# A change to a kernel

A Trainium2 kernel in raw Bass. Each change is traced through the code before it is run; then its result is given, and at the end why.

## The inputs

The reference program's inputs, by name, type and shape:

~~~text
x: float32 [8, 256, 512]
ctx_512: float32 [8, 256, 128]
L0_attn_w_in: float32 [2048, 512]
L0_attn_w_out: float32 [512, 1024]
L0_attn_conv_w: float32 [1024, 1, 4]
L0_attn_conv_b: float32 [1024]
L0_attn_D: float32 [1024]
L0_xattn_Wq: float32 [512, 512]
L0_xattn_Wkv_expand: float32 [1024, 128]
L0_xattn_Wout: float32 [512, 512]
L0_ffn_W_router: float32 [512, 8]
L0_ffn_We_gate: float32 [8, 512, 352]
L0_ffn_We_up: float32 [8, 512, 352]
L0_ffn_We_down: float32 [8, 352, 512]
L0_ffn_Ws_gate: float32 [512, 704]
L0_ffn_Ws_up: float32 [512, 704]
L0_ffn_Ws_down: float32 [704, 512]
~~~

## The kernel

This version passes the check below. Parts that the changes do not touch are left out, as marked.

~~~python
from contextlib import ExitStack
import concourse.bass as bass
from concourse import mybir
F32 = mybir.dt.float32
F32R = mybir.dt.float32r
BF16 = mybir.dt.bfloat16
I32 = mybir.dt.int32
U32 = mybir.dt.uint32
ALU = mybir.AluOpType
ACT = mybir.ActivationFunctionType
AX_X = mybir.AxisListType.X
P = 128
B, S, D = 8, 256, 512
T = B * S
GT = 512
GROUPS = T // GT
GB = GT // S
# ... lines 18 to 23 left out
def three_pass(pe, out, a_hi, a_lo, b_hi, b_lo, first, last):
    pe.matmul(out, a_hi, b_lo, start=first, stop=False)
    pe.matmul(out, a_lo, b_hi, start=False, stop=False)
    return pe.matmul(out, a_hi, b_hi, start=False, stop=last)
# ... lines 28 to 60 left out
def gated_conv(nc, x_t, x_tok, w_in, w_out, conv_w, conv_b, gain, x1_dram, arena, cross, x1, ln, ident,
               xt_next, ctx_t, ctx_next, c_hi, c_lo, split_dram, rounded, own_b):
    with ExitStack() as ctx:
        def sb(name, shape, dt=F32):
            return ctx.enter_context(nc.sbuf_tensor(name, shape, dt))
        def sem(name):
            return ctx.enter_context(nc.semaphore(name))
# ... lines 68 to 133 left out
        def stack_ahead(queue, stack, r, tile):
            for h in range(HC):
                queue.dma_start(stack[r * HD:(r + 1) * HD, :, h].bitcast(F32), tile[h * HD:(h + 1) * HD, :, 0:S].bitcast(F32))\
# ... lines 137 to 149 left out
        def _(sp):
# ... lines 151 to 175 left out
            def store_ahead(kind, tile):
                for u in range(2):
                    sp.dma_start(split_dram[1, u, kind].rearrange("p (c t) -> p c t", c=DC // 2).bitcast(F32),
                                 tile[:, 2 * u:2 * u + 2, S:2 * S].bitcast(F32)).then_inc(ahead_stored, 16)
# ... lines 180 to 235 left out
        def _(act):
            act.preload_act_table_set("silu_and_others")
            def split_x(g):
                act.wait_ge(x_loaded, 16 * g)
                act.wait_ge(proj_done, JC * g)
                act.activation(x_hi[:], x_raw[:], ACT.Copy).then_inc(x_hi_done, 1)
            def h_round(g, j):
# ... lines 243 to 245 left out
                act.activation(h_hi[:, j], hf[:, j % 2], ACT.Copy).then_inc(h_hi_done, 1)
            def split_w(u):
                act.wait_ge(w_loaded[u % 2], 16 * ((u + 1) // 2))
                act.activation(w_unit(u, True), w_raw[:, u % 2], ACT.Copy).then_inc(w_hi_done, 1)
            act.sem_inc(gate_free, BANKS)
            for c in range(DC):
                act.wait_ge(chunk_loaded[c], 32)
                act.activation(wi_hi[:, 0, c].rearrange("p s m -> p (s m)"), w_raw[:, 0, c * 2 * P:(c + 1) * 2 * P], ACT.Copy)
                act.activation(x_hi[:, c], x_raw[:, c], ACT.Copy).then_inc(x_hi_done, 1)
# ... lines 255 to 257 left out
            def group(g):
                for j in range(JC):
# ... lines 260 to 267 left out
                    if isinstance(g, int) and g == LAST:
                        if j == 2:
                            act.wait_ge(consts_loaded, 48 + 32)
                            act.activation(c_hi[:].rearrange("p b t -> p (b t)"), ctx_next[:], ACT.Copy)\
# ... lines 272 to 287 left out
            for n, (kind, c) in enumerate(AHEAD):
                act.wait_ge(ahead_ready, n + 1)
                act.activation(ahead_hi(kind, c), ahead_bank(n), ACT.Copy).then_inc(ahead_hi_done, 1)
# ... lines 291 to 293 left out
        def _(dve):
# ... lines 295 to 304 left out
            def conv(g):
                for j in range(JC):
# ... lines 307 to 313 left out
                    for s in range(1, TAPS):
                        if s > 1:
                            dve.wait_ge(tap_step, (TAPS - 2) * (JC * g + j) + s - 1)
                        ins = dve.scalar_tensor_tensor(xc[:, j % 2, :, s:S], xi[:, :, 0:S - s],
                                                       taps[:, j, TAPS - 1 - s:TAPS - s], xc[:, j % 2, :, s:S],
# ... lines 319 to 349 left out
        def _(pe):
            def project(g):
                pe.wait_ge(x_lo_done, g)
                for j in range(JC):
# ... lines 354 to 358 left out
                    for side, c in order:
# ... lines 360 to 363 left out
                        mm = three_pass(pe, ps_proj[:, j % 2, side], wi_hi[:, j, c, side], wi_lo[:, j, c, side],
                                        x_hi[:, c], x_lo[:, c], c == 0, c == DC - 1)
                    mm.then_inc(proj_done, 1)
            def output(g, first, end):
                pe.wait_ge(w_lo_done, W_UNITS)
                pe.wait_ge(out_free, TILES * g)
                for j in range(first, end):
                    pe.wait_ge(h_lo_done, JC * g + j + 1)
                    for t in range(TILES):
                        mm = three_pass(pe, ps_out[:, t], h_hi[:, j, t * P:(t + 1) * P], h_lo[:, j, t * P:(t + 1) * P],
# ... lines 374 to 376 left out
            def ahead(n, kind, c):
# ... lines 378 to 382 left out
                cols = slice(c * P, (c + 1) * P)
                if kind == "k":
# ... lines 385 to 387 left out
                    mm = three_pass(pe, to, cross.kv_hi[:, 0, cols], cross.kv_lo[:, 0, cols],
                                    c_hi[:].rearrange("p b t -> p (b t)"), c_lo[:].rearrange("p b t -> p (b t)"),
                                    True, True)
                if kind == "x":
# ... lines 392 to 394 left out
                    for t in range(TILES):
                        mm = pe.transpose(to[:, t * P:(t + 1) * P], xt_next[:, t, cols], ident[:])
                if kind == "q":
# ... lines 398 to 400 left out
                    for j in range(DC):
                        mm = three_pass(pe, to, cross.q_hi[:, j, cols], cross.q_lo[:, j, cols], x_hi[:, j], x_lo[:, j],
# ... lines 403 to 428 left out
def cross_attention(nc, x1_dram, ctx_t, weights, x2_dram, left_ln, ident, xt, c_raw, res, ln, spare, c_hi, c_lo, split_dram,
                    rounded, own_a, own_b, ws_gate_up):
    with ExitStack() as ctx:
        def sb(name, shape, dt=F32):
            return ctx.enter_context(nc.sbuf_tensor("b_" + name, shape, dt))
        def sem(name):
            return ctx.enter_context(nc.semaphore("b_" + name))
        def pair(name):
            return [sem(name + "_even"), sem(name + "_odd")]
        wq_hi, wq_lo, wkv_hi, wkv_lo = weights.q_hi, weights.q_lo, weights.kv_hi, weights.kv_lo
        wo_hi, wo_lo = weights.o_hi, weights.o_lo
        UH = HEADS // 2
        UC = DC // 2
        BT = S // P
# ... lines 443 to 445 left out
        KH, KL, QH, QL = range(4)
# ... lines 447 to 449 left out
        x_hi = sb("x_hi", [P, DC, S], F32R)
        x_lo = sb("x_lo", [P, DC, S], F32R)
        split = spare[:, 0:16 * S].rearrange("p (u s c t) -> p u s c t", u=2, s=4, c=UC)
        a_hi = spare[:, 16 * S:20 * S].rearrange("p (c t) -> p c t", c=DC)
        a_lo = spare[:, 20 * S:24 * S].rearrange("p (c t) -> p c t", c=DC)
        sk, sq = ((r[:, 0:2 * UH * S].rearrange("p (u i t) -> p u i t", u=2, i=UH),
                   sb(name, [P, 2, UH, S], F32R)[:]) for name, r in (("sk", rounded[1]), ("sq", rounded[0])))
# ... lines 457 to 459 left out
        m_split = sb("m_split", [HD + UH, 2, S], F32R)
        m_hi, m_lo = m_split[0:UH], m_split[HD:HD + UH]
        pt = sb("pt", [P, HEADS, 3 * P])
        rinv = own_a[:, 2 * UH * S:2 * UH * S + S]
        r_hi = sb("r_hi", [P, S], F32R)
        r_lo = sb("r_lo", [P, S], F32R)
        a_raw = sb("a_raw", [P, DC, S])
        left_bias = sb("left_bias", [P, TILES])
        bln = Moments(sb, "x2", BT)
        ps_pj = ctx.enter_context(nc.psum_tensor("b_ps_pj", [P, 2, 512], F32))
# ... lines 470 to 478 left out
        xkq_hi_done = sem("xkq_hi_done")
        xkq_lo_done = sem("xkq_lo_done")
        split_stored = sem("split_stored")
        stack_loaded = pair("stack_loaded")
        v_ready = sem("v_ready")
        v_done = sem("v_done")
        s_ready = sem("s_ready")
        max_done = sem("max_done")
        m_ready = sem("m_ready")
        m_hi_done = sem("m_hi_done")
        m_lo_done = sem("m_lo_done")
        m_loaded = sem("m_loaded")
        e_ready = sem("e_ready")
        exp_done = sem("exp_done")
        cut_done = sem("cut_done")
        sums_o_ready = sem("sums_o_ready")
        rinv_lo_done = sem("rinv_lo_done")
        r_hi_o_kept = sem("r_hi_o_kept")
        spread_ready = sem("spread_ready")
        a_raw_done = sem("a_raw_done")
        a_hi_done = sem("a_hi_done")
        a_lo_done = sem("a_lo_done")
        out_ready = sem("out_ready")
        out_added = sem("out_added")
        ln_step = sem("ln_step")
        var_done = sem("var_done")
# ... lines 505 to 510 stand in the diff
        def real(b):
            return 0 <= b < B
        def half(tile, b):
            return tile[:, BT * (b % GB):BT * (b % GB) + BT]
        def rows_of(dram, b):
            return dram[b // GB][:, BT * (b % GB):BT * (b % GB) + BT]
        def projected(t):
            return {-1: GB, 0: B}.get(t, t + 2)
        def x_count(b, u):
            return 6 * (b - GB) + u + 1
        def k_count(b, u):
            return 6 * (b - GB) + 3 + 2 * u
        def q_count(b, u):
            return 6 * (b - GB) + 4 + 2 * u
        def split_count(b, u):
            return 32 * (2 * (b - GB) + u + 1)
        def sums_count(b):
            return 3 * b + 1
        def o_count(b, u):
            return 3 * b + 2 + u
        def inverse_count(b):
            return 2 * b + 1
        def inverse_lo_count(b):
            return 2 * b + 2
        def r_hi_count(b):
            return 1 + 3 * b + 1
        def o_kept_count(b, u):
# ... lines 538 to 543 stand in the diff
            def store_k(b, u):
                sp.wait_ge(xkq_lo_done, k_count(b, u))
                sp.wait_ge(stack_loaded[u], 96 * (b - 2))
                sp.dma_start(split_dram[b % 2, u, KH:KL + 1].rearrange("s p n -> p s n").bitcast(F32),
                             split[:, u, KH:KL + 1].rearrange("p s c t -> p s (c t)").bitcast(F32))\
                    .then_inc(split_stored, 16)
            def store_q(b, u):
                sp.wait_ge(xkq_lo_done, q_count(b, u))
                sp.dma_start(split_dram[b % 2, u, QH:QL + 1].rearrange("s p n -> p s n").bitcast(F32),
                             split[:, u, QH:QL + 1].rearrange("p s c t -> p s (c t)").bitcast(F32))\
                    .then_inc(split_stored, 16)
            def load_stack(b, u):
                if b >= GB:
                    sp.wait_ge(split_stored, split_count(b, max(u, int(b == GB))))
                    sp.wait_ge(e_ready, order(b - 2, u, UH - 1) + 1)
                for into, parts in ((sk, (KH, KL, KH)), (sq, (QL, QH, QH))):
                    for r, s in enumerate(parts):
                        sp.dma_start(into[b % 2][r * HD:(r + 1) * HD, u].rearrange("p (c h) t -> p c h t", c=UC).bitcast(F32),
                                     split_dram[b % 2, u, s].rearrange("(h r) (c t) -> r c h t", h=HC, c=UC).bitcast(F32))\
# ... lines 563 to 568 stand in the diff
                sp.wait_ge(xkq_ready, x_count(b - 2, 1))
                if b // GB == LAST:
                    sp.wait_ge(normed_stored, 16)
                sp.dma_start(half(xt, b), rows_of(x1_dram, b)).then_inc(inputs_loaded[b % 2], 16)
                sp.wait_ge(c_lo_done, b - 2 - GB + 1)
                sp.dma_start(c_raw[:, (b % 2) * S:(b % 2 + 1) * S],
                             ctx_t[b // GB][:, (b % 2) * S:(b % 2 + 1) * S]).then_inc(inputs_loaded[b % 2], 16)
            def load_res(b):
                if b >= GB:
                    sp.wait_ge(normed_stored, 16 + 16 * (b - 1))
                    sp.wait_ge(out_added, 2 * (b - 1))
                sp.dma_start(half(res, b), rows_of(x1_dram, b)).then_inc(res_loaded, 16)
            for u in range(2):
                load_stack(1, u)
            for t in range(FIRST_T, END_T):
                b = projected(t)
                if 0 <= t - 2 < NORMED:
                    sp.wait_ge(normed_done, TILES + BT * (t - 2) + BT)
                    sp.dma_start(rows_of(x2_dram, t - 2), half(res, t - 2)).then_inc(normed_stored, 16)
                if t == 1:
                    sp.wait_ge(normed_stored, 16)
                    load_res(0)
                    load_res(1)
                if real(t):
                    load_peaks(t, 1)
                if real(b + 2):
# ... lines 595 to 597 left out
                if real(b):
                    store_k(b, 0)
                    store_q(b, 0)
                if real(t + 2) and t >= 0:
                    load_stack(t + 2, 0)
                if real(b):
                    store_k(b, 1)
                if t >= 0 and real(t + 1):
                    load_peaks(t + 1, 0)
                if real(b):
# ... lines 608 to 613 left out
                if real(t + 2) and t >= 0:
# ... lines 615 to 618 left out
            sp.wait_ge(e_ready, order(B - 2, 1, UH - 1) + 1)
# ... lines 620 to 625 left out
        def _(pool):
            def context(b):
                pool.wait_ge(c_hi_done, b - GB + 1)
                pool.tensor_tensor(c_lo[:, b % 2], c_raw[:, (b % 2) * S:(b % 2 + 1) * S], c_hi[:, b % 2].bitcast(F32),
# ... lines 630 to 636 left out
            def rest(b, u):
                pool.wait_ge(a_hi_done, 2 * b + u + 1)
                cs = slice(UC * u, UC * u + UC)
# ... lines 640 to 659 left out
            for t in range(0, B):
                if real(projected(t)):
# ... lines 662 to 665 left out
                        if t == 0 and u == 0 and i == 7:
                            pool.wait_ge(var_done, 1)
                            pool.tensor_tensor(left_ln.rstd[:], left_ln.var[:], left_ln.power[:], ALU.pow)\
                                .then_inc(rstd_done, 1)
                        if t and u == 0 and i in (3, 4):
                            rest(t - 1, i - 3)
                if 0 <= t - 1 < NORMED:
                    pool.wait_ge(var_done, 1 + t)
                    pool.tensor_tensor(bln.rstd[:], bln.var[:], bln.power[:], ALU.pow).then_inc(rstd_done, 1)
        @block.scalar
        def _(act):
            act.preload_act_table_set("exp_and_others")
            def context(b):
                if b >= 2 * GB:
                    act.wait_ge(inputs_loaded[b % 2], 32 * (b // 2 - 1))
                act.wait_ge(v_ready, 2 * (b - 2) + 2)
                act.activation(c_hi[:, b % 2], c_raw[:, (b % 2) * S:(b % 2 + 1) * S], ACT.Copy).then_inc(c_hi_done, 1)
            def turned(b, u):
                act.wait_ge(xkq_ready, x_count(b, u))
                if b > GB:
                    act.wait_ge(xkq_ready, q_count(b - 1, 1))
                act.activation(x_hi[:, UC * u:UC * u + UC].rearrange("p c t -> p (c t)"), ps_pj[:, u], ACT.Copy)\
                    .then_inc(xkq_hi_done, 1)
            def keys(b, u):
# ... lines 690 to 696 stand in the diff
            def peaks(b, u):
                act.wait_ge(m_ready, 2 * b + u + 1)
                if b:
                    act.wait_ge(m_loaded, 32 * (2 * (b - 1) + u + 1))
                act.activation(m_hi[:, u], ps_o[0:UH, 1 - u, 0:S], ACT.Copy).then_inc(m_hi_done, 1)
            def values(b, k):
                act.wait_ge(v_ready, 2 * b + k + 1)
                if b >= 2:
                    act.wait_ge(sums_o_ready, o_count(b - 2, 1))
                act.activation(v[:, b % 2, k], ps_pj[:, k], ACT.Copy).then_inc(v_done, 1)
            def exponent(b, u, i):
                act.wait_ge(e_ready, order(b, u, i) + 1)
                if b and u == 0 and i == 0:
                    act.wait_ge(sums_o_ready, o_count(b - 1, 1))
                act.activation(pt[:, UH * u + i], ps_x[:, i % 2, 0:3 * P], ACT.Exp, scale=SCALE).then_inc(exp_done, 1)
            def fill(t, u, i):
                b = projected(t)
                if u == 0:
                    if real(b):
                        if i == 0:
                            context(b)
                            turned(b, 0)
                        if i == 1:
                            turned(b, 1)
                        if i == 2:
                            keys(b, 0)
                        if i == 4:
                            queries(b, 0)
                else:
                    if real(b):
                        if i == 0:
# ... lines 728 to 738 stand in the diff
                    act.wait_ge(spread_ready, 2 * b)
                act.activation(r_hi[:], rinv[:], ACT.Copy).then_inc(r_hi_o_kept, 1)
                for u in range(2):
                    act.wait_ge(sums_o_ready, o_count(b, u))
                    if b:
                        act.wait_ge(a_lo_done, 2 * (b - 1) + u + 1)
                    act.activation(a_raw[:, UC * u:UC * u + UC].rearrange("p c t -> p (c t)"), ps_o[:, u], ACT.Copy)\
                        .then_inc(r_hi_o_kept, 1)
            def attended(b, u):
                act.wait_ge(a_raw_done, 2 * b + u + 1)
                if b:
                    act.wait_ge(out_ready, 2 * b)
                cs = slice(UC * u, UC * u + UC)
                act.activation(a_hi[:, cs], a_raw[:, cs], ACT.Copy).then_inc(a_hi_done, 1)
            values(0, 0)
            values(0, 1)
            context(GB)
            turned(GB, 0)
            turned(GB, 1)
            keys(GB, 0)
            queries(GB, 0)
# ... lines 760 to 765 stand in the diff
                for u in range(2):
# ... lines 767 to 773 stand in the diff
                        if t >= 1 and u == 0 and i in (2, 3):
                            attended(t - 1, i - 2)
                        if t == 0 and u == 1 and 3 <= i < 3 + TILES:
                            if i == 3:
                                act.wait_ge(ln_step, TILES + 7)
                            k = i - 3
                            act.activation(res[:, k], res[:, k], ACT.Identity, scale=left_ln.rstd[:, k:k + 1],
                                           bias=left_bias[:, k:k + 1]).then_inc(normed_done, 1)
                keep(t)
            for u in range(2):
                attended(B - 1, u)
        @block.vector
        def _(dve):
            def turned(b, u):
                dve.wait_ge(xkq_hi_done, x_count(b, u))
                cs = slice(UC * u, UC * u + UC)
                dve.tensor_tensor(x_lo[:, cs].rearrange("p c t -> p (c t)"), ps_pj[:, u],
# ... lines 791 to 797 stand in the diff
                dve.wait_ge(xkq_hi_done, q_count(b, u))
                dve.tensor_tensor(split[:, u, QL].rearrange("p c t -> p (c t)"), ps_pj[:, 1],
                                  split[:, u, QH].rearrange("p c t -> p (c t)").bitcast(F32), ALU.subtract)\
                    .then_inc(xkq_lo_done, 1)
            def peaks(b, u):
                dve.wait_ge(m_hi_done, 2 * b + u + 1)
                dve.tensor_tensor(m_lo[:, u], ps_o[0:UH, 1 - u, 0:S], m_hi[:, u].bitcast(F32), ALU.subtract)\
                    .then_inc(m_lo_done, 1)
            def maxima(b, u, i):
                n = order(b, u, i)
                if n >= 2:
                    dve.wait_ge(max_done, n - 1)
                dve.wait_ge(s_ready, n + 1)
                for k, cols in ((0, slice(0, P)), (1, slice(P, 3 * P))):
                    ins = dve.tensor_tensor_reduce(dump[:, n % 2, cols], ps_s[:, n % 2, cols], mask[:, cols],
                                                   -1.0, 3e38, ALU.add, ALU.min, peak[:, u, k, i:i + 1])
                ins.then_inc(max_done, 1)
            def add(b, k):
                if k == 0:
                    dve.wait_ge(res_loaded, 16 * max(b + 1, GB))
                dve.wait_ge(out_ready, 2 * b + k + 1)
                r = half(res, b)[:, k]
                dve.tensor_tensor(r, ps_pj[:, 0], r, ALU.add).then_inc(out_added, 1)
            def norm_step(b, k):
# ... lines 822 to 830 left out
            def invert(b):
                dve.wait_ge(sums_o_ready, sums_count(b))
                dve.reciprocal(rinv, ps_x[:, 0, 0:S]).then_inc(rinv_lo_done, 1)
                dve.wait_ge(r_hi_o_kept, r_hi_count(b))
                dve.tensor_tensor(r_lo[:], rinv[:], r_hi[:].bitcast(F32), ALU.subtract).then_inc(rinv_lo_done, 1)
            def normalize(b, u):
                dve.wait_ge(spread_ready, 2 * b + u + 1)
                a = a_raw[:, UC * u:UC * u + UC].rearrange("p c t -> p (c t)")
                dve.tensor_tensor(a, ps_o[:, u], a, ALU.mult).then_inc(a_raw_done, 1)
            def fill(t, u, i):
                b, o = projected(t), t - 1
                if u == 0:
                    if i < BT and 0 <= t - 2 < NORMED:
                        normed(t - 2, i)
                    if real(b):
                        if i < 2:
                            turned(b, i)
                        if i == 3:
                            keys(b, 0)
                        if i == 5:
                            queries(b, 0)
                    if i == 7 and real(o):
                        add(o, 0)
                else:
                    if real(b):
                        if i == 1:
                            keys(b, 1)
                        if i == 5:
                            queries(b, 1)
                    if real(o):
                        if i == 2:
                            norm_step(o, 0)
                        if i == 3:
                            add(o, 1)
                        if i >= 4:
                            norm_step(o, i - 3)
            dve.wait_ge(consts, 3)
            for i in range(UH):
                maxima(0, 0, i)
# ... lines 870 to 876 stand in the diff
                if i == 0:
# ... lines 878 to 886 stand in the diff
                        if real(t + 1):
                            maxima(t + 1, u, i)
# ... lines 889 to 895 stand in the diff
                        if t == 0 and u == 0 and i < TILES + 3:
                            moments_step(dve, res, left_ln, i, ln_step, 0, var_done)
                        if t == 0 and u == 1 and i == 2:
                            dve.wait_ge(rstd_done, 1)
                            dve.scalar_tensor_tensor(left_bias[:], left_ln.mean[:], -1.0, left_ln.rstd[:], ALU.mult,
                                                     ALU.mult).then_inc(ln_step, 1)
                invert(t)
            for u in range(2):
                normalize(B - 1, u)
            for u in range(2):
                dve.wait_ge(a_hi_done, 2 * (B - 1) + u + 1)
                cs = slice(UC * u, UC * u + UC)
                dve.tensor_tensor(a_lo[:, cs], a_raw[:, cs], a_hi[:, cs].bitcast(F32), ALU.subtract).then_inc(a_lo_done, 1)
            for k in range(BT):
                dve.bn_stats(ln.stats[:, k], res[:, k])
            for k in range(BT):
                add(B - 1, k)
                dve.wait_ge(out_added, 2 * (B - 1) + k + 1)
                dve.bn_stats(ln.stats[:, BT + k], res[:, BT + k])
        @block.tensor
        def _(pe):
            def turn(b, u):
                pe.wait_ge(v_done, 2 * (b - 2) + u + 1)
                if u == 0 and b >= 2 * GB:
                    pe.wait_ge(inputs_loaded[b % 2], 32 * (b // 2 - 1))
                for c in range(UC):
                    for k in range(BT):
                        mm = pe.transpose(ps_pj[:, u, c * S + k * P:c * S + (k + 1) * P],
                                          half(xt, b)[:, k, (UC * u + c) * P:(UC * u + c + 1) * P], ident[:])
                mm.then_inc(xkq_ready, 1)
            def keys(b, u):
                if u == 0:
# ... lines 928 to 944 stand in the diff
                                    x_hi[:, j], x_lo[:, j], j == 0, j == DC - 1)
                if c % UC == UC - 1:
                    mm.then_inc(xkq_ready, 1)
            def value(b, k):
# ... lines 949 to 955 stand in the diff
                    if real(p):
                        pe.wait_ge(xkq_lo_done, q_count(p, 1))
                    else:
                        pe.wait_ge(v_done, 2 * t + 2)
                rows = slice(k * P, (k + 1) * P)
                three_pass(pe, ps_pj[:, k], c_hi[:, b % 2, rows], c_lo[:, b % 2, rows], wkv_hi[:, 1], wkv_lo[:, 1],
                           True, True).then_inc(v_ready, 1)
            def out(b, k, part):
                t = b + 1
                pe.wait_ge(a_lo_done, 2 * b + part + 1)
                if part == 0:
                    if k == 1:
                        pe.wait_ge(out_added, 2 * b + 1)
                    elif real(t + 2):
                        pe.wait_ge(xkq_lo_done, k_count(t + 2, 0))
                    elif t < B:
                        pe.wait_ge(v_done, 2 * t + 1)
                    else:
                        pe.wait_ge(out_added, 2 * b)
                rows = slice(k * P, (k + 1) * P)
                for c in range(UC * part, UC * part + UC):
                    mm = three_pass(pe, ps_pj[:, 0], a_hi[:, c, rows], a_lo[:, c, rows], wo_hi[:, c], wo_lo[:, c],
                                    c == 0, c == DC - 1)
                if part == 1:
# ... lines 980 to 991 left out
            def peaks(b, u):
                pe.wait_ge(max_done, order(b, u, UH - 1) + 1)
                t = b if u == 1 else b - 1
                if t >= 1:
                    pe.wait_ge(a_raw_done, 2 * (t - 1) + (1 if u == 1 else 2))
                for r in range(BT):
                    mm = pe.transpose(ps_o[0:UH, 1 - u, r * P:(r + 1) * P], peak[:, u, r], ident[:])
                mm.then_inc(m_ready, 1)
            def below_peak(b, u, i):
# ... lines 1001 to 1009 left out
                for r in range(BT):
                    mm = pe.matmul(ps_x[:, i % 2, 2 * r * P:(2 + r) * P], k[:, r * P:(r + 1) * P], q[:, r * P:S],
                                   start=True, stop=True)
                mm.then_inc(e_ready, 1)
            def attend(b):
                pe.wait_ge(exp_done, HEADS * (b + 1) - 1)
                for c in range(DC):
                    pe.wait_ge(cut_done, HEADS * b + HC * (c + 1))
                    for r in range(BT):
                        for h in range(HC):
                            mm = pe.matmul(ps_x[h * HD:(h + 1) * HD, 0, r * P:S], pick[:, c],
# ... lines 1021 to 1024 left out
                for c in range(DC):
                    if c == 0:
                        pe.wait_ge(m_lo_done, 2 * b + 2)
                    if c == UC and real(b + 1):
                        pe.wait_ge(m_lo_done, 2 * b + 3)
                    if c % UC == 0 and b:
                        pe.wait_ge(a_raw_done, 2 * (b - 1) + c // UC + 1)
                    for r in range(BT):
                        for h in range(HC):
                            head = HC * c + h
                            mm = pe.matmul(ps_o[h * HD:(h + 1) * HD, c // UC, c % UC * S + r * P:(c % UC + 1) * S],
                                           v[:, b % 2, r, head * HD:(head + 1) * HD], pt[:, head, 2 * r * P:(2 + r) * P],
                                           start=r == 0, stop=r == BT - 1)
                    if c % UC == UC - 1:
                        mm.then_inc(sums_o_ready, 1)
            def spread_out(b):
# ... lines 1041 to 1043 left out
                for u in range(2):
                    pe.wait_ge(r_hi_o_kept, o_kept_count(b, u))
                    for c in range(UC):
                        to = ps_o[:, u, c * S:(c + 1) * S]
                        pe.matmul(to, spread[:, UC * u + c], r_lo[:], start=True, stop=False)
                        mm = pe.matmul(to, spread[:, UC * u + c], r_hi[:], start=False, stop=True)
                    mm.then_inc(spread_ready, 1)
            def fill(t, u, i):
                b, o = projected(t), t - 1
                if u == 0:
                    if real(b):
                        if i == 0:
                            turn(b, 0)
                            turn(b, 1)
                        if i == 2:
                            keys(b, 0)
                        if i in (3, 4):
                            query(b, i - 3)
                    if real(o) and i in (5, 6):
                        out(o, 0, i - 5)
                else:
                    if real(b):
                        if i == 0:
                            keys(b, 1)
                        if i in (3, 4):
# ... lines 1069 to 1076 stand in the diff
                    value(0, i)
# ... lines 1078 to 1094 stand in the diff
                        if real(t + 1):
                            scores(t + 1, u, i)
# ... lines 1097 to 1103 stand in the diff
                        fill(t, u, i)
                attend(t)
            spread_out(B - 1)
            for k in range(BT):
                for part in range(2):
                    out(B - 1, k, part)
E_N = 8
DE = 352
DS = 704
E_UNITS = (P, P, DE - 2 * P)
S_UNITS = DS // P + 1
HALF = DS - (S_UNITS - 1) * P
S_ROWS = [slice(0, P)] * (S_UNITS - 1) + [slice(P - HALF, P)]
SLOTS = 256
BLOCKS = SLOTS // P
PAIRS = 2 * T // SLOTS
SINGLES = E_N - 1
E_TILES = PAIRS + SINGLES
SPAN = 3
NB = BLOCKS * PAIRS + SINGLES + 1
NT = T // P
F16 = mybir.dt.float16
class Routing:
    def __init__(self, sb):
# ... lines 1128 to 1132 left out
class Shared:
# ... lines 1134 to 1180 left out
    def x_round(self, act, n, c):
        act.wait_ge(self.x_ready, DC * n + c + 1)
        act.activation(self.x_hi[:, c], self.ps_x[:, c % 2], ACT.Copy).then_inc(self.x_hi_done, 1)
# ... lines 1184 to 1187 left out
    def hidden(self, pe, n, u, x_done=None, w_done=None):
        pe.wait_ge(self.h_done, self.U * n + max(0, u - 1))
        for s, column in ((0, u * P), (1, DS + HALF + u * P)):
# ... lines 1191 to 1193 left out
            for c in range(DC):
# ... lines 1195 to 1198 left out
                mm = three_pass(pe, self.ps_h[:, u % 2, s], self.gu_hi[:, c, at], self.gu_lo[:, c, at],
                                self.x_hi[:, c], self.x_lo[:, c], c == 0, c == DC - 1)
        mm.then_inc(self.h_ready, 1)
    def gate(self, act, n, u):
# ... lines 1203 to 1209 left out
        act.activation(self.h_hi[rows, u], self.hf[rows, u % 2], ACT.Copy).then_inc(self.h_hi_done, 1)
# ... lines 1211 to 1224 left out
    def down(self, pe, n, t):
        pe.wait_ge(self.out_free, TILES * n + t + 1)
        for u, rows in enumerate(S_ROWS):
            pe.wait_ge(self.h_lo_done, self.U * n + u + 1)
            mm = three_pass(pe, self.ps_out[:, t % 2], self.h_hi[rows, u, t * P:(t + 1) * P],
# ... lines 1230 to 1235 left out
def route(nc, x2_dram, w_router, sums, ln, ident, shared, w_gate_up, w_down, we_gate_up, we_down, raw, xg, x2_rows,
          kept, x_next, x_other, lg_t, rt):
    with ExitStack() as ctx:
        def sb(name, shape, dt=F32):
            return ctx.enter_context(nc.sbuf_tensor("r_" + name, shape, dt))
        def sem(name):
            return ctx.enter_context(nc.semaphore("r_" + name))
        xt = (x_next[:], x_other)
        before = sb("before", [P, P])
# ... lines 1245 to 1331 left out
        def _(sp):
            def load(g):
                sp.dma_start(xt[g % 2], x2_dram[g]).then_inc(loaded[g % 2], 16)
            def load_part(k):
                if k >= 2:
                    sp.wait_ge(part_lo_done, k - 1)
                _, _, rows, cols, src = parts[k]
                dst = w_part[rows, k % 2, 0:cols]
                if cols == 2 * D:
# ... lines 1341 to 1357 left out
        def _(pool):
# ... lines 1359 to 1392 left out
            for k, (hi, lo, rows, cols, _) in enumerate(parts):
# ... lines 1394 to 1396 left out
                pool.tensor_tensor(lo, w_part[rows, k % 2, 0:cols], hi.bitcast(F32), ALU.subtract).then_inc(part_lo_done, 1)
# ... lines 1398 to 1403 left out
        def _(act):
            act.preload_act_table_set("exp_and_others")
            def split_part(k):
                hi, _, rows, cols, _ = parts[k]
                act.wait_ge(part_loaded[k % 2], 16 * (k // 2))
                act.activation(hi, w_part[rows, k % 2, 0:cols], ACT.Copy).then_inc(part_hi_done, 1)
            for g in range(GROUPS):
                for c in range(DC):
# ... lines 1412 to 1414 left out
                    if g == 0 and c == 1:
                        act.wait_ge(w_loaded, 16)
                        act.wait_ge(consts, 1)
                        act.activation(w_hi_lo[:, :, 0:E_N], w_raw[:], ACT.Copy).then_inc(w_hi_done, 1)
                    if g and c == 1:
                        act.wait_ge(lg_chunk, DC * g)
                        act.activation(lg_t[:, (g - 1) * GT:g * GT], ps_l[0:2 * E_N, (g - 1) % 2], ACT.Copy).then_inc(lg_read, 1)
# ... lines 1422 to 1424 left out
            act.activation(lg_t[:, LAST * GT:T], ps_l[0:2 * E_N, LAST % 2], ACT.Copy).then_inc(lg_read, 1)
# ... lines 1426 to 1608 left out
def experts(nc, x2_rows, w_gate_up, w_down, y_dram, ident, raw, xg, x2_first, x2_next, y, spare, y_stored, rt):
    with ExitStack() as ctx:
        def sb(name, shape, dt=F32):
            return ctx.enter_context(nc.sbuf_tensor("e_" + name, shape, dt))
        def sem(name):
            return ctx.enter_context(nc.semaphore("e_" + name))
# ... lines 1615 to 1623 left out
        index = sb("index", [P, BLOCKS], I32)
# ... lines 1625 to 1728 left out
        def _(pool):
# ... lines 1730 to 1732 left out
            def gather(m, k):
                if exists(m, k):
# ... lines 1735 to 1737 left out
                    pool.tensor_copy(index[:, 0:n], rt.token_of[:, at(blocks(m, k), n)]).then_inc(indexed, 1)
                    pool.wait_ge(indexed, number(m, k))
                    pool.tensor_tensor(carrier[:], carrier[:], carrier[:], ALU.add).then_inc(carried, 1)
                    for b in range(n):
                        pool.indirect_dma_start(xg[:, b], None, x2_rows,
                                                bass.IndirectOffsetOnAxis(ap=index[:, b:b + 1], axis=0)).then_inc(x_gathered, 16)
# ... lines 1744 to 1749 left out
        def _(act):
            act.preload_act_table_set("silu_and_others")
            def split_x(m, k):
                if exists(m, k):
                    done = count(m, k, HALVES, 1)
                    if small(k):
                        act.wait_ge(x_ready, done + 1)
                        act.activation(x_hi[:, k % 2, :, 0:P], ps_x[:].rearrange("p a c n -> p (a c) n")[:, :, 0:P], ACT.Copy)\
                            .then_inc(x_hi_done, 1)
                    else:
                        for a in range(HALVES):
                            act.wait_ge(x_ready, done + a + 1)
                            act.activation(x_hi[:, k % 2, a * HC2:(a + 1) * HC2], ps_x[:, a], ACT.Copy).then_inc(x_hi_done, 1)
            def split_gate_up(m, k, c):
                if exists(m, k):
                    if not is_tile(m, k, 0):
                        act.wait_ge(gu_loaded[c], 16 * number(m, k))
                    act.activation(gu_hi[:, k % 2, c], gu_raw[:, c], ACT.Copy).then_inc(gu_hi_done, 1)
            def split_down(m, k, units=slice(0, U)):
# ... lines 1769 to 1771 left out
                act.activation(dn_hi[:, units], dn_raw[k % 2][:, units], ACT.Copy).then_inc(dn_hi_done, 1)
# ... lines 1773 to 1776 left out
            def round_hidden(m, k, u):
                n = E_UNITS[u]
                act.wait_ge(h_done, count(m, k, U, 1) + u + 1)
                act.activation(h_hi[0:n, u], hf[0:n, u], ACT.Copy).then_inc(h_hi_done, 1)
            def output(m, k):
                act.wait_ge(y_ready, count(m, k, BLOCKS, 1) + 2)
                act.wait_ge(y_stored, 16 * number(m, k))
                act.activation(y[:, 1], ps_y[:, 1], ACT.Copy).then_inc(y_read, 1)
# ... lines 1785 to 1806 left out
            def small_tile(m, k):
# ... lines 1808 to 1815 left out
                act.activation(small_hi[:, 0:2], ps_t[:, 0:2], ACT.Copy)
                act.activation(small_hi[0:last, 2], ps_t[0:last, 2], ACT.Copy).then_inc(h_hi_done, 1)
# ... lines 1818 to 1920 left out
        def _(pe):
            def turn(m, k):
                if exists(m, k):
# ... lines 1924 to 1927 left out
                    for a in range(HALVES):
                        for c in range(HC2):
                            for b in range(n):
                                cols = slice((a * HC2 + c) * P, (a * HC2 + c + 1) * P)
                                mm = pe.transpose(ps_x[:, a, c, b * P:(b + 1) * P], xg[:, b, cols], ident[:])
# ... lines 1933 to 1940 left out
            def hidden(m, k, u, sides=(0, 1)):
                n, p = E_UNITS[u], k % 2
                for s in sides:
                    cols = slice(s * DE + u * P, s * DE + u * P + n)
                    for c in range(DC):
                        if u == 0 and s == 0:
                            wait_inputs(m, k, c)
                        mm = three_pass(pe, ps_h[0:n, u, s], gu_hi[:, p, c, cols], gu_lo[:, p, c, cols],
# ... lines 1949 to 1951 left out
            def small_hidden(m, k, s):
                p = k % 2
                cols = slice(s * DE, (s + 1) * DE)
                for c in range(DC):
                    if s == 0:
                        wait_inputs(m, k, c)
                    mm = three_pass(pe, bank(s), x_hi[:, p, c, 0:P], x_lo[:, p, c, 0:P],
                                    gu_hi[:, p, c, cols], gu_lo[:, p, c, cols], c == 0, c == DC - 1)
# ... lines 1960 to 1965 left out
            def small_down(m, k):
# ... lines 1967 to 1969 left out
                for u, n in enumerate(E_UNITS):
                    mm = three_pass(pe, ps_y[:, 0], small_hi[0:n, u], small_lo[0:n, u], dn_hi[0:n, u], dn_lo[0:n, u],
                                    u == 0, u == U - 1)
                mm.then_inc(y_ready, 1)
            def down(m, k, b, units):
                for u in units:
# ... lines 1976 to 1981 left out
                    mm = three_pass(pe, ps_y[:, b], h_hi[0:n, u, b * P:(b + 1) * P], h_lo[0:n, u, b * P:(b + 1) * P],
# ... lines 1983 to 2017 left out
def combine(nc, x2_tiles, y_dram, out_tiles, ident, shared, kept, xt, y_stored, own_b, rt):
    with ExitStack() as ctx:
        def sb(name, shape, dt=F32):
            return ctx.enter_context(nc.sbuf_tensor("c_" + name, shape, dt))
        def sem(name):
            return ctx.enter_context(nc.semaphore("c_" + name))
# ... lines 2024 to 2026 left out
        index = sb("index", [P, 2, TILES], I32)
# ... lines 2028 to 2078 left out
        def _(pool):
            def gather(n, into, done):
# ... lines 2081 to 2087 left out
                pool.tensor_copy(index[:], slots).then_inc(indexed, 1)
                pool.wait_ge(indexed, n + 1)
                pool.tensor_tensor(carrier[:], carrier[:], carrier[:], ALU.add).then_inc(carried, 1)
                for t in range(TILES):
                    for k in range(2):
                        pool.indirect_dma_start(into[:, k, t], None, y_dram,
                                                bass.IndirectOffsetOnAxis(ap=index[:, k, t:t + 1], axis=0)).then_inc(done, 16)
# ... lines 2095 to 2226 left out
def program(nc, x_t, x_tok, w_in, w_out, conv_w, conv_b, gain, ctx_t, w_q, w_kv, w_o, w_router, we_gate_up, we_down,
# ... lines 2228 to 2230 left out
    split = nc.dram_tensor("qk_split", (GB, 2, 4, P, 2 * S), F32R, kind="Internal").ap()
# ... lines 2232 to 2234 left out
    with ExitStack() as ctx:
        def sb(name, shape, dt=F32):
            return ctx.enter_context(nc.sbuf_tensor("f_" + name, shape, dt))
# ... lines 2238 to 2247 left out
        with nc.sbuf_tensor("arena", [P, 2 * JC * DC * 2 * P], F32R) as arena, \
                nc.sbuf_tensor("ctx_next", [P, GT], F32) as ctx_next, \
                nc.sbuf_tensor("c_hi", [P, GB, S], F32R) as c_hi, nc.sbuf_tensor("c_lo", [P, GB, S], F32R) as c_lo:
            cross = CrossWeights(arena[:], w_q, w_kv, w_o)
            gated_conv(nc, x_t, x_tok, w_in, w_out, conv_w, conv_b, gain, x1, arena[:], cross, sums, conv_ln, ident,
                       x_next, ctx_t, ctx_next, c_hi, c_lo, split, rounded, own_b)
            cross_attention(nc, x1, ctx_t, cross, x2_tiles, conv_ln, ident, x_next, ctx_next, sums, ln,
                            arena[:, 5 * DC * D:], c_hi, c_lo, split,
# ... lines 2256 to 2306 left out
def kernel(**inputs):
# ... lines 2308 to 2314 left out
    out = nc.dram_tensor("out", (B, S, D), F32, kind="ExternalOutput").ap()
# ... lines 2316 to 2318 left out
~~~

## The check

Each version is built for the chip and then run in the instruction-level simulator with its race detector on. The run must end, and the outputs must be finite and agree with the reference within bounds. A version can fail by a data race, a semaphore race, a deadlock, NaN or inf, wrong values, a read of memory that it has not written, or a refusal by the build. The simulator fills memory that was never written with NaN and refuses most reads of bytes that still belong to an earlier tile.

## Change 1, to the kernel above

~~~diff
--- before.py
+++ after.py
@@ -505,6 +505,7 @@
         rstd_done = sem("rstd_done")
         normed_done = sem("normed_done")
         normed_stored = sem("normed_stored")
+        VALUES_AT = (1, 3)
         FIRST_T, END_T = -1, B + 1
         NORMED = B - GB
         spread_from = a_raw[:, 0:2].rearrange("p a t -> p (a t)").rearrange("p (c h m) -> p c h m", c=HC, h=HC)
@@ -538,6 +539,8 @@
             return 1 + 3 * b + 2 + u
         def order(b, u, i):
             return HEADS * b + UH * u + i
+        def key_bank(b, u):
+            return ps_pj[:, 0 if b == GB else u]
         block = ctx.enter_context(nc.Block())
         @block.sync
         def _(sp):
@@ -563,6 +566,8 @@
                             .then_inc(stack_loaded[u], 16)
             def load_peaks(b, u):
                 sp.wait_ge(m_lo_done, 2 * b + u + 1)
+                if b == 0 and u == 1:
+                    sp.wait_ge(e_ready, 1)
                 for r, m in ((K_ROWS, m_hi), (K_ROWS + 1, m_lo)):
                     sp.dma_start(sq[b % 2][r:r + 1, u].bitcast(F32), m[:, u].bitcast(F32)).then_inc(m_loaded, 16)
             def load_inputs(b):
@@ -690,7 +695,7 @@
                 act.wait_ge(xkq_ready, k_count(b, u))
                 if b > GB:
                     act.wait_ge(split_stored, split_count(b - 1, u))
-                act.activation(split[:, u, KH].rearrange("p c t -> p (c t)"), ps_pj[:, u], ACT.Copy).then_inc(xkq_hi_done, 1)
+                act.activation(split[:, u, KH].rearrange("p c t -> p (c t)"), key_bank(b, u), ACT.Copy).then_inc(xkq_hi_done, 1)
             def queries(b, u):
                 act.wait_ge(xkq_ready, q_count(b, u))
                 act.activation(split[:, u, QH].rearrange("p c t -> p (c t)"), ps_pj[:, 1], ACT.Copy).then_inc(xkq_hi_done, 1)
@@ -728,11 +733,13 @@
                             keys(b, 1)
                         if i == 4:
                             queries(b, 1)
-                    if real(t + 1):
+                    if t and real(t + 1):
                         if i == 5:
                             values(t + 1, 0)
                         if i == 6:
                             values(t + 1, 1)
+                if t == 0 and u == 0 and i in VALUES_AT:
+                    values(1, VALUES_AT.index(i))
             def keep(b):
                 act.wait_ge(rinv_lo_done, inverse_count(b))
                 if b:
@@ -760,6 +767,7 @@
             peaks(0, 0)
             keys(GB, 1)
             queries(GB, 1)
+            peaks(0, 1)
             act.wait_ge(consts, 12)
             act.activation(spread[:], spread_from.rearrange("p c h m -> p c (h m)"), ACT.Copy).then_inc(r_hi_o_kept, 1)
             for t in range(B):
@@ -767,7 +775,7 @@
                     for i in range(UH):
                         exponent(t, u, i)
                         fill(t, u, i)
-                        if i == 4 and u == 0:
+                        if i == 4 and u == 0 and t:
                             peaks(t, 1)
                         if i == 1 and u == 1 and real(t + 1):
                             peaks(t + 1, 0)
@@ -791,7 +799,7 @@
                                   x_hi[:, cs].rearrange("p c t -> p (c t)").bitcast(F32), ALU.subtract).then_inc(xkq_lo_done, 1)
             def keys(b, u):
                 dve.wait_ge(xkq_hi_done, k_count(b, u))
-                dve.tensor_tensor(split[:, u, KL].rearrange("p c t -> p (c t)"), ps_pj[:, u],
+                dve.tensor_tensor(split[:, u, KL].rearrange("p c t -> p (c t)"), key_bank(b, u),
                                   split[:, u, KH].rearrange("p c t -> p (c t)").bitcast(F32), ALU.subtract)\
                     .then_inc(xkq_lo_done, 1)
             def queries(b, u):
@@ -870,7 +878,7 @@
                 if i == 2:
                     turned(GB, 0)
                     turned(GB, 1)
-                if i == 3:
+                if i == 4:
                     keys(GB, 0)
             for i in range(UH):
                 maxima(0, 1, i)
@@ -878,9 +886,11 @@
                     queries(GB, 0)
                 if i == 1:
                     peaks(0, 0)
+                if i == 2:
                     keys(GB, 1)
-                if i == 5:
+                if i == 6:
                     queries(GB, 1)
+            peaks(0, 1)
             for t in range(B):
                 for u in range(2):
                     for i in range(UH):
@@ -889,7 +899,7 @@
                         fill(t, u, i)
                         if t >= 1 and u == 0 and i in (1, 2):
                             normalize(t - 1, i - 1)
-                        if u == 0 and i == 5:
+                        if u == 0 and i == 5 and t:
                             peaks(t, 1)
                         if u == 1 and i == 2 and real(t + 1):
                             peaks(t + 1, 0)
@@ -928,17 +938,17 @@
                     pe.wait_ge(c_lo_done, b - GB + 1)
                     pe.wait_ge(xkq_lo_done, x_count(b, 0))
                 else:
-                    pe.wait_ge(xkq_lo_done, q_count(b, 0))
+                    pe.wait_ge(xkq_lo_done, k_count(b, 0) if b == GB else q_count(b, 0))
                 for c in range(UC):
                     cols = slice((UC * u + c) * P, (UC * u + c + 1) * P)
-                    mm = three_pass(pe, ps_pj[:, u, c * S:(c + 1) * S], wkv_hi[:, 0, cols], wkv_lo[:, 0, cols],
+                    mm = three_pass(pe, key_bank(b, u)[:, c * S:(c + 1) * S], wkv_hi[:, 0, cols], wkv_lo[:, 0, cols],
                                     c_hi[:, b % 2], c_lo[:, b % 2], True, True)
                 mm.then_inc(xkq_ready, 1)
             def query(b, c):
                 if c == 0:
                     pe.wait_ge(xkq_lo_done, x_count(b, 1))
                 if c == UC:
-                    pe.wait_ge(xkq_lo_done, k_count(b, 1))
+                    pe.wait_ge(xkq_lo_done, q_count(b, 0) if b == GB else k_count(b, 1))
                 cols = slice(c * P, (c + 1) * P)
                 for j in range(DC):
                     mm = three_pass(pe, ps_pj[:, 1, c % UC * S:(c % UC + 1) * S], wq_hi[:, j, cols], wq_lo[:, j, cols],
@@ -949,7 +959,7 @@
                 t = b - 1
                 p = projected(t)
                 if t == 0:
-                    pe.wait_ge(xkq_lo_done, q_count(GB, 1) if k else k_count(GB, 0))
+                    pe.wait_ge(xkq_lo_done, q_count(GB, 1) if k else k_count(GB, 1))
                 elif t >= 1 and k == 0:
                     pe.wait_ge(out_added, 2 * t)
                 elif t >= 1:
@@ -1069,8 +1079,10 @@
                             query(b, i - 1)
                     if real(o) and i in (1, 2):
                         out(o, 1, i - 1)
-                    if real(t + 1) and i in (5, 6):
+                    if t and real(t + 1) and i in (5, 6):
                         value(t + 1, i - 5)
+                if t == 0 and u == 0 and i in VALUES_AT:
+                    value(1, VALUES_AT.index(i))
             for i in range(UH):
                 scores(0, 0, i)
                 if i < BT:
@@ -1078,17 +1090,18 @@
                 if i == 2:
                     turn(GB, 0)
                     turn(GB, 1)
-                if i == 3:
+                if i == 4:
                     keys(GB, 0)
-                if i in (5, 7):
-                    query(GB, (i - 5) // 2)
+                if i in (5, 6):
+                    query(GB, i - 5)
             for i in range(UH):
                 scores(0, 1, i)
                 if i == 0:
                     peaks(0, 0)
                     keys(GB, 1)
-                if i in (2, 4):
-                    query(GB, UC + (i - 2) // 2)
+                if i in (3, 5):
+                    query(GB, UC + (i - 3) // 2)
+            peaks(0, 1)
             for t in range(B):
                 for u in range(2):
                     for i in range(UH):
@@ -1097,7 +1110,7 @@
                         below_peak(t, u, i)
                         if t >= 1 and u == 0 and i == 1:
                             spread_out(t - 1)
-                        if u == 0 and i == 4:
+                        if u == 0 and i == 4 and t:
                             peaks(t, 1)
                         if u == 1 and i == 1 and real(t + 1):
                             peaks(t + 1, 0)
~~~

### Trace

1. Hunks in order.
- VALUES_AT = (1, 3): a new Python tuple, local to `cross_attention`.
- `key_bank(b, u)`: bank 0 of `ps_pj` when b == 2, otherwise bank u.
- SP `load_peaks(0,1)`: an extra wait `e_ready >= 1`.
- ACT `keys`: reads `key_bank`.
- ACT `fill`: `values(1,k)` moves from t=0,u=1,i=5/6 to t=0,u=0,i=1/3.
- ACT prologue: `peaks(0,1)` is added, and the main-loop one is now guarded by `and t`.
- DVE: `keys` reads `key_bank`. `keys(GB,0)` goes to i=4, `keys(GB,1)` to i=2, `queries(GB,1)` to i=6, and `peaks(0,1)` into the prologue.
- PE `keys`/`query`: for b == GB the waits become k_count(b,0) and q_count(b,0), and the output becomes `key_bank`.
- PE `value`: at t==0, k=0 the wait is k_count(GB,1).
- PE prologue positions change, `value(1,k)` moves to u=0,i=1/3, and `peaks(0,1)` moves to the prologue.

2. Constants: GB=2, BT=2, UC=2; UH is 8, since i reaches 7. For b=2 the counts are x0=1, x1=2, k0=3, q0=4, k1=5, q1=6. Do the three engines keep that order?
- PE: turn, turn, keys0 (i=4), query 0 and 1 (i=5,6), keys1 (second loop i=0), query 2 and 3 (i=3,5).
- ACT: turned, turned, keys0, queries0, peaks(0,0), keys1, queries1, peaks(0,1).
- DVE: turned, turned (i=2), keys0 (i=4), queries0 (second loop i=0), peaks(0,0) (i=1), keys1 (i=2), queries1 (i=6), peaks(0,1).

The order x0,x1,k0,q0,k1,q1 holds on all three, so the counts mean what their names say.

3. Bank 0 of `ps_pj` for b=2. Its uses are value(0,0), turn(2,0), keys(2,0), keys(2,1), value(1,0).
- turn waits `v_done >= 1`, so ACT has read value(0,0).
- keys(2,0) waits `xkq_lo_done >= 1`. DVE's turned(2,0) waited on ACT's `xkq_hi_done`, so both reads are over.
- keys(2,1) now writes bank 0 and waits `k_count(b,0)` = 3. DVE keys(2,0) raises it after waiting `xkq_hi_done >= 3`, which covers ACT's read.
- value(1,0) waits k_count(GB,1) = 5, the DVE read of keys(2,1) from bank 0. With the key moved, this is the right count.

The PSUM page of the Trainium skill makes a same-bank access by two engines an error; here each write follows both reads.

4. Bank 1: value(0,1), turn(2,1), query 0/1, query 2/3, value(1,1).
- query c=0 waits `x_count(b,1)` = 2.
- query c=UC waits q_count(b,0) = 4, the DVE read of queries(2,0), itself after ACT's. keys(2,1) no longer touches bank 1, so dropping the k1 wait loses nothing there.
- value(1,1) waits 6, the last read of bank 1.
- Start flags: query c=0 finishes its j loop before c=1 starts in the other half of the bank. No open group is cleared.

5. Does query(2,0), issued before k0 is read, collide with keys(2,0)? Keys sit in bank 0 and queries in bank 1. Different banks, so nothing to order.

6. Deadlock in the prologue. The waits inside `scores` are left out; with two banks in `ps_s`, it presumably waits for the maxima two steps earlier.
- First loop: PE scores(0,0,4) then needs maxima(0,0,2), issued before DVE's `turned`. turned needs ACT turned, which needs PE turn at i=2. Met.
- DVE stops at keys(2,0) after maxima 4, needing ACT keys, which needs PE keys at i=4. PE has passed scores 4 and its waits x0 and c_lo. Met. PE scores 5 and 6 need maxima 3 and 4, already issued.
- Second loop: DVE queries0 after maxima(0,1,0) needs PE query(2,1) from the first loop's i=6. DVE peaks(0,0) needs ACT peaks, needing PE peaks at i=0, which needs `max_done` 8. DVE keys1 at i=2 needs PE keys1 at i=0, which waits k0. PE query 2 at i=3 needs q0, raised at DVE i=0. DVE queries1 at i=6 needs query 3 at PE i=5; scores 6 needs only maxima 4.
- PE peaks(0,1) needs `max_done` 16, after DVE maxima(0,1,7), which does not depend on ACT peaks(0,1). DVE then waits `m_hi_done` 2 from ACT.

No cycle appears.

7. `peaks(0,1)` early: PE writes `ps_o[0:8, 0, 0:256]`. peaks(0,0) used bank 1. attend(0) starts bank 0 after `m_lo_done >= 2`, the DVE read. ACT writes `m_hi[:,1]` for the first time, so no DMA is still reading it. Later peaks(1,1) waits `m_loaded` 32*(0+1+1) = 64, unchanged. `peak[:,1]` is next written by maxima(1,1,·), which waits on `s_ready` from a later PE matmul; the TensorE page says matmuls complete in program order, so the transposes are done.

8. Can `m_loaded` now be met by mixed increments? load_peaks(0,0) brings 32; load_peaks(0,1) brings the next 32, and `m_lo_done >= 2` can now come before the first pair lands. The DMA page warns of exactly this sharing. The added `sp.wait_ge(e_ready, 1)` holds the second pair until below_peak(0,0,0) has finished. Its own wait stands in lines left out, but it reads the row of peaks, so it must wait for 32. Then load_peaks(1,0) needs `m_lo_done` 3, which follows PE peaks(1,0) at t=0,u=1,i=1, after below_peak(0,1,0). No mixing there either.

9. Does the SP wait hang? At t=0 SP reaches `load_peaks(0,1)` first. e_ready 1 needs load_peaks(0,0), which no printed line issues; it has to be in the omitted part at t=-1. Before the change, `m_lo_done >= 2` was already reached only after PE's t=0,u=0,i=4, hence after below_peak(0,0,0). The new wait asks nothing stricter than that did.

10. values(1,k) in the main loop. ACT at t=0,u=0,i=1, after exponent(0,0,1), waits `v_ready` 3; PE issues value(1,0) after below_peak(0,0,1), with its wait of 5 already met in the prologue. At i=3, below_peak(0,0,3) needs exponent 1, which precedes. Both engines place the pair identically. Operands: `c_hi[:,1]`/`c_lo[:,1]` hold batch 1; context(2) writes index 0, and context(3) waits `v_ready >= 4`. `v[:,1,k]` has no earlier reader among printed lines; where `v` is declared is left out. turn(3,u) at t=1 waits `v_done` 3 and 4. projected(0)=8 is not real, so nothing else uses `ps_pj` at t=0.

11. For t >= 1 the guards `and t` and `t and` keep the former calls, and `key_bank` returns bank u for b >= 3 with the old waits q_count(b,0) and k_count(b,1). At the last trip t=7, real(8) is false, as before. Nothing is called twice or lost.

12. Weighing: no fault found. The riskiest new access is keys(2,1) writing bank 0 straight after keys(2,0); `k_count(b, 0) if b == GB` closes it, together with value(1,0)'s count of 5. The mixed `m_loaded` risk is closed by the `e_ready` wait. What remains is the omitted lines in `scores`, `below_peak` and the declaration of `v`. The forecast is a pass.

Verdict before the run: it passes the check (chance of passing: 88 in 100).

### Result

The version passed the check. It also gave the right result on a Trainium2 chip.

## Why change 1 passed

A near version failed with a semaphore race:

~~~text
SemaphoreRace: SP (I-1690) increments semaphore 154:b_m_loaded from 32 to 48 and is not ordered after PE (I-3855)'s wait for it >= 32, which can be met by SP (I-1677) (incremented it to 16), SP (I-1678) (incremented it to 32) and also by SP (I-1678) (incremented it to 32) and this update: on hardware the wait may pass after either.
~~~

From that version to this one:

~~~diff
--- before.py
+++ after.py
@@ -567,4 +567,6 @@
             def load_peaks(b, u):
                 sp.wait_ge(m_lo_done, 2 * b + u + 1)
+                if b == 0 and u == 1:
+                    sp.wait_ge(e_ready, 1)
                 for r, m in ((K_ROWS, m_hi), (K_ROWS + 1, m_lo)):
                     sp.dma_start(sq[b % 2][r:r + 1, u].bitcast(F32), m[:, u].bitcast(F32)).then_inc(m_loaded, 16)
~~~

The place most likely to break is `m_loaded`. Each `load_peaks` call adds 2 × 16 = 32 to it. Moving `peaks(0, 1)` into the prologue lets `m_lo_done` reach 2 before PE's first `below_peak`. `load_peaks(0, 1)` could then be issued while the pair from `load_peaks(0, 0)` is still in flight, and both count on one semaphore.

The near version lacks only the `e_ready` wait, and its message says exactly this. SP (I-1690) raises `b_m_loaded` from 32 to 48 without being ordered after PE (I-3855)'s wait for `>= 32`. I-1690 is likely the first DMA of `load_peaks(0, 1)`, and I-3855 likely the wait in `below_peak(0, 0, 0)`.

The deciding rule comes from the message and the Trainium skill's DMA page: with two DMAs in flight on one semaphore, increments of the later can fill the count before the earlier has landed.

`sp.wait_ge(e_ready, 1)` closes it. That count comes from the last matmul of `below_peak(0, 0, 0)`, so PE's wait has already passed when SP issues the second pair.

In the earlier kernel the same order came from position: PE issued `peaks(0, 1)` at `u == 0 and i == 4`, after `below_peak(0, 0, 0)`, and `m_lo_done >= 2` followed from it.

The `ps_pj` move holds too: `value(1, 0)` waits `k_count(GB, 1)` = 5, the last read of bank 0.

The trace in hindsight. The forecast was right. Step 8 decided it: it asked whether `m_loaded` could be met by mixed increments and closed that with the `e_ready` wait, the very lines the near version lacks.

The counts 1 to 6, the waits of 16, 32 and 64, and the bank order recompute.

Step 8 inferred `below_peak`'s wait for 32 from its purpose; the message now shows a PE wait for `>= 32`. Step 9 placed `load_peaks(0, 0)` in left-out lines; the run's end settles that it is issued in time. Step 6 presumed the wait in `scores`, and step 10 the one in `below_peak` for `exponent`; the run shows no deadlock.

To carry over. When a change moves the producer of a DMA's start condition earlier, check whether that DMA can now be in flight with an earlier one on the same semaphore while a wait for the earlier count is still pending. If so, look for a wait before the later DMA, either on the earlier DMA's full count or on the consumer's completion.
